# A change to a kernel

A Trainium2 kernel in raw Bass. Each change is traced through the code before it is run; then its result is given, and at the end why.

## The inputs

From the reference program:

~~~python
kernel_name = 'mk_seq_postln_d1_jaxref_r4_79ec0b'
_drawn_inputs = setup_inputs
def setup_inputs(seed: int=0):
    np.random.seed(seed)
    _w = jnp.asarray
    def _L0_attn_setup():
        import jax, jax.numpy as jnp
        import numpy as np
        H = 16
        DK = 128
        DV = 128
        M = 64
        EPS = 1e-05
        CLAMP = 32.0
        ROPE_BASE = 10000.0
        def _rope(x, cos, sin):
            x1, x2 = jnp.split(x, 2, axis=-1)
            return jnp.concatenate([x1 * cos - x2 * sin, x2 * cos + x1 * sin], axis=-1)
        key = jax.random.key(seed)
        ks = jax.random.split(key, 9)
        B, T, D = (1, 512, 512)
        sc = 0.02
        return {'hidden_states': jax.random.normal(ks[0], (B, T, D), jnp.float32), 'Wq': jax.random.normal(ks[1], (H * DK, D), jnp.float32) * sc, 'Wk': jax.random.normal(ks[2], (H * DK, D), jnp.float32) * sc, 'Wv': jax.random.normal(ks[3], (H * DV, D), jnp.float32) * sc, 'Wg': jax.random.normal(ks[4], (H * DV, D), jnp.float32) * sc, 'Wo': jax.random.normal(ks[5], (D, H * DV), jnp.float32) * sc, 'Ws1': jax.random.normal(ks[6], (16, D), jnp.float32) * sc, 'Ws2': jax.random.normal(ks[7], (H * M, 16), jnp.float32) * sc, 'bs2': jnp.zeros((H * M,), jnp.float32), 'g_norm_weight': jnp.ones((DV,), jnp.float32)}
    _L0_attn_in = _L0_attn_setup()
    def _L0_ffn_setup():
        import jax, jax.numpy as jnp
        import numpy as np
        key = jax.random.key(seed)
        k1, k2, k3, k4 = jax.random.split(key, 4)
        B, S, D_IN, D_OUT = (4, 1024, 512, 512)
        x = jax.random.normal(k1, (B, S, D_IN), dtype=jnp.float32)
        weight = jax.random.normal(k2, (D_OUT, D_IN), dtype=jnp.float32) * 0.02
        scale_weight = jax.random.uniform(k3, (D_OUT,), dtype=jnp.float32, minval=0.5, maxval=1.5)
        bias = jax.random.normal(k4, (D_OUT,), dtype=jnp.float32) * 0.02
        return {'x': x, 'weight': weight, 'scale_weight': scale_weight, 'bias': bias}
    _L0_ffn_in = _L0_ffn_setup()
    _d = {'L0_attn_hidden_states': _L0_attn_in['hidden_states'], 'L0_attn_Wq': _L0_attn_in['Wq'], 'L0_attn_Wk': _L0_attn_in['Wk'], 'L0_attn_Wv': _L0_attn_in['Wv'], 'L0_attn_Wg': _L0_attn_in['Wg'], 'L0_attn_Wo': _L0_attn_in['Wo'], 'L0_attn_Ws1': _L0_attn_in['Ws1'], 'L0_attn_Ws2': _L0_attn_in['Ws2'], 'L0_attn_bs2': _L0_attn_in['bs2'], 'L0_attn_g_norm_weight': _L0_attn_in['g_norm_weight'], 'L0_ffn_weight': _L0_ffn_in['weight'], 'L0_ffn_scale_weight': _L0_ffn_in['scale_weight'], 'L0_ffn_bias': _L0_ffn_in['bias']}
    _x0 = _d['L0_attn_hidden_states']
    _d['L0_attn_hidden_states'] = jax.random.normal(jax.random.fold_in(jax.random.key(seed), 1), (4, 512, 512), dtype=_x0.dtype)
    del _x0
    return _d
def setup_inputs(seed=0):
    import zlib
    import numpy as np
    out = dict(_drawn_inputs(seed))
    spreads = {'L0_attn_bs2': (0.0, 0.8), 'L0_attn_g_norm_weight': (1.0, 0.2)}
    factors = {'L0_attn_Wq': 8.0,
     'L0_attn_Wk': 8.0,
     'L0_attn_Ws1': 8.0,
     'L0_attn_Ws2': 8.0,
     'L0_ffn_bias': 3.39}
    for name, (base, spread) in spreads.items():
        noise = np.random.default_rng([zlib.crc32(name.encode()), seed]).standard_normal(out[name].shape)
        drawn = base * np.exp(spread * noise) if base else spread * noise
        out[name] = jnp.asarray(drawn.astype(out[name].dtype))
    for name, factor in factors.items():
        out[name] = (out[name] * factor).astype(out[name].dtype)
    return out
~~~

## The kernel

This version passes the check below. Parts that the changes do not touch are left out, as marked.

~~~python
from contextlib import ExitStack
import concourse.bass as bass
from concourse import mybir
P = 128
BATCH, T, D = 4, 512, 512
HEADS, DK, DV, M = 16, 128, 128, 64
RANK = 16
HG = 4
GROUPS = HEADS // HG
CB = T // P
CHUNKS = BATCH * CB
STEPS = GROUPS * CHUNKS
KT = D // P
F = HG * DK
H = HG * M
CLAMP, EPS = 32.0, 1e-5
SCALE = DK ** -0.5
WQ, WK, WV, WG, WO = range(5)
# ... lines 19 to 30 left out
def gated_slot_attention_block(nc, hs_cols, hs_rows, w_groups, ws1, small_in, ffn_w, ffn_scale, ffn_bias, out):
    with ExitStack() as ctx:
        def sb(name, cols, dt=F32):
            return ctx.enter_context(nc.sbuf_tensor(name, [P, cols], dt))
        def bank(name):
            return ctx.enter_context(nc.psum_tensor(name, [P, 512], F32))
        def sem(name):
            return ctx.enter_context(nc.semaphore(name))
        x_dram = nc.dram_tensor("x_scratch", (1 + CHUNKS + STEPS, P, D), F32, kind="Internal").ap()
# ... lines 40 to 42 left out
        wo_hi, wo_lo = sb("wo_hi", HG * D, F32R), sb("wo_lo", HG * D, F32R)
# ... lines 44 to 50 left out
        o_blocks, oT_raw = o_turning[:, 0:F], o_turning[:, F:2 * F]
        ws2_raw = o_turning[:, :]
        ones = sb("ones", P)
        minus_half = sb("minus_half", HG)
# ... lines 55 to 67 left out
        qT, kT = [[sb(f"{n}{s}", HG * 2 * P) for s in range(2)] for n in ("qT", "kT")]
# ... lines 69 to 71 left out
        enzT = sb("enzT", H)
        cumsT = [sb(f"cumsT{s}", H) for s in range(2)]
        ok_max, p_sum, sum_sq = sb("ok_max", HG), sb("p_sum", HG), sb("sum_sq", HG)
        eps_sum, var, rms = sb("eps_sum", HG), sb("var", HG), sb("rms", HG)
# ... lines 76 to 78 left out
        oT_hi, oT_lo = oT[:, 0:F], oT[:, F:2 * F]
        last_oT_hi, last_oT_lo = u_all[:, 0:F], u_all[:, F:2 * F]
        ws2_low = oT
        part = [sb(f"part{s}", D) for s in range(2)]
        bank_qv, bank_kg, bank_t, bank_a, bank_c, bank_e = [
            bank(n) for n in ("bank_qv", "bank_kg", "bank_t", "bank_a", "bank_c", "bank_e")]
# ... lines 85 to 105 left out
        def quarters(t):
            return [t[:, D * s:D * s + D] for s in range(LAST)]
        x_row, x1, x1T_hi, x1T_lo = [quarters(t) for t in (w_raw[1], w_raw[0], w_hi[2], w_lo[2])]
        x1_bias, y_row, z = [[t[:, :] for t in four] for four in (
            (qT[0][:, 0:D], kv[0][:, 0:D], kv[1][:, 0:D], qT[0][:, D:2 * D]), (kT[0][:, 0:D], kv[0][:, D:2 * D], kv[1][:, D:2 * D], w2_and_sq), (gate[0], gate[1], masked, rope_a))]
        banks_T, banks_ffn = (bank_c, bank_e, bank_a, bank_s), (bank_qv, bank_kg, bank_t, bank_o)
        def bank_g(n):
            return bank_qv if n == 2 else bank_kg
# ... lines 114 to 119 left out
        const_in, ws1_in, ws2_in, scale_in = sem("const_in"), sem("ws1_in"), sem("ws2_in"), sem("scale_in")
        part_in = [sem(f"part_in{s}") for s in range(2)]
        first_in = [[sem(f"first_in{m}_{k}") for k in range(KT)] for m in range(4)]
        first_hs_in = sem("first_hs_in")
        first_hi_made, first_lo_made = sem("first_hi_made"), sem("first_lo_made")
        stored = [sem(f"stored{s}") for s in range(2)]
        hs_in = [sem(f"hs_in{s}") for s in range(2)]
        w_in = [sem(f"w_in{s}") for s in range(2)]
        halves_set, ones_set, ws2_made = sem("halves_set"), sem("ones_set"), sem("ws2_made")
        u_mm, u_hi_made, u_made = sem("u_mm"), sem("u_hi_made"), sem("u_made")
        ws1_hi_made, ws1_lo_made = sem("ws1_hi_made"), sem("ws1_lo_made")
        hs_hi_made, hs_lo_made = sem("hs_hi_made"), sem("hs_lo_made")
        w_hi_made, wq_lo_made, wk_lo_made, wv_lo_made, wg_lo_made, wo_hi_made, wo_lo_made = [
            sem(n) for n in ("w_hi_made", "wq_lo_made", "wk_lo_made", "wv_lo_made", "wg_lo_made", "wo_hi_made",
                             "wo_lo_made")]
        q_mm, k_mm, v_mm, g_mm, s_mm, out_mm = [sem(n) for n in ("q_mm", "k_mm", "v_mm", "g_mm", "s_mm", "out_mm")]
        a_mm, okT_mm, w2_mm, o_mm, states_mm, sT_mm = [
            sem(n) for n in ("a_mm", "okT_mm", "w2_mm", "o_mm", "states_mm", "sT_mm")]
        pT_mm, ok_mm, oT_mm, s1_mm = [sem(n) for n in ("pT_mm", "ok_mm", "oT_mm", "s1_mm")]
        s1_made, k_states_made = sem("s1_made"), sem("k_states_made")
        q_turned, q_summed, k_turned, k_summed = [sem(n) for n in ("q_turned", "q_summed", "k_turned", "k_summed")]
        v_made, states_made, a_masked, w2_masked = [
            sem(n) for n in ("v_made", "states_made", "a_masked", "w2_masked")]
        th_made, gate_made, s_clipped, es_made, sT_clipped, esT_made, cumsT_made = [
            sem(n) for n in ("th_made", "gate_made", "s_clipped", "es_made", "sT_clipped", "esT_made", "cumsT_made")]
        o_blocks_made, o_blocks_out, oT_in = [sem(n) for n in ("o_blocks_made", "o_blocks_out", "oT_in")]
        k_blocks_made, k_blocks_out, k_in = [sem(n) for n in ("k_blocks_made", "k_blocks_out", "k_in")]
        ok_scaled, ok_maxed, ok_shifted, prob_made, prob_summed, pT_made = [
            sem(n) for n in ("ok_scaled", "ok_maxed", "ok_shifted", "prob_made", "prob_summed", "pT_made")]
        o_squared, sq_summed, eps_scaled, var_made, rms_made, o_gated_made, o_norm_made = [
            sem(n) for n in ("o_squared", "sq_summed", "eps_scaled", "var_made", "rms_made", "o_gated_made",
                             "o_norm_made")]
        oT_hi_made, oT_lo_made, part_made = sem("oT_hi_made"), sem("oT_lo_made"), sem("part_made")
        bias_in, wf_scaled_made, wf_hi_made, wf_lo_made = [
            sem(n) for n in ("bias_in", "wf_scaled_made", "wf_hi_made", "wf_lo_made")]
        x_in = [sem(f"x_in{s}") for s in range(LAST)]
        z_out = [sem(f"z_out{s}") for s in range(LAST)]
        norm_sems = [[sem(f"{name}_{what}_made") for what in
                      ("stats", "mean_var", "var_eps", "neg_mean", "rstd", "shift", "rows")]
                     for name in ("first", "second")]
        biased_made, x1T_mm, x1T_hi_made, x1T_lo_made, ffn_mm, y_made = [
            sem(n) for n in ("biased_made", "x1T_mm", "x1T_hi_made", "x1T_lo_made", "ffn_mm", "y_made")]
        LOOP_STORES = [STEPS // 2, STEPS // 2]
# ... lines 163 to 166 left out
        def blocks(ap):
            return ap.rearrange("p (h b x) -> p h b x", h=HG, x=32)
        def blocks_first(ap):
            return ap.rearrange("p (b h x) -> p h b x", h=HG, x=32)
        def of_chunk(pair, j):
            buffer, e = pair_of(j)
            return pair[buffer][:, :].rearrange("p (h e t) -> p h e t", h=HG, e=2)[:, :, e, :]
# ... lines 174 to 179 left out
        def carried(u, c):
            return u * (CB - 1) + (c + 1)
        def all_steps_in_line(body):
            for u in range(GROUPS * BATCH):
                g, b = divmod(u, BATCH)
                last = b == BATCH - 1
                changes = last and g < GROUPS - 1
                for c in range(CB):
                    body(u, g, b, c, changes, CB if changes or not last else CB - 1 - c)
        SLOT = {WQ: 1, WK: 0, WV: 1, WG: 0, WO: 0}
# ... lines 190 to 193 left out
        def next_raw_in(m, g):
            return g * 3 + (2 if m == WK else 3) if m in (WK, WG) else g * 2 + (1 if m == WQ else 2)
# ... lines 196 to 200 left out
        second_ropes = (k_blocks[:, :], part[1][:, :])
# ... lines 202 to 225 left out
        def per_block(ap):
            return ap.rearrange("p (h a x) -> p h a x", h=HG, x=32)
        def turned_blocks(ap):
            return ap.rearrange("p (a h x) -> p h a x", h=HG, x=32)
        def per_head(ap, n=HG):
            return ap.rearrange("p (h x) -> p h x", h=n)
        def over_heads(ap, n=HG):
# ... lines 233 to 251 left out
        def _(sp):
# ... lines 253 to 269 left out
            for k in range(KT):
                load_first(WV, k)
            sp.dma_start(ws2_raw, small_in[:, TABLE_COLS:]).then_inc(ws2_in, 16)
            for k in range(KT):
                load_first(WG, k)
# ... lines 275 to 284 left out
            def load_row(j, s):
                sp.dma_start(x_row[s], x_dram[j + (1 + STEPS)]).then_inc(x_in[s], 16)
# ... lines 287 to 299 left out
            def load_o(j):
                sp.wait_ge(o_blocks_out, 64 * j)
                sp.dma_start(oT_raw, o_dram).then_inc(oT_in, 16)
# ... lines 303 to 311 left out
            def step(u, g, b, c, last, left):
                if left == CB - 1:
                    sp.dma_start(w_raw[1][:, :], ffn_w).then_inc(w_in[1], 16)
                    sp.wait_ge(hs_lo_made, STEPS)
                    sp.dma_start(scale_row[:, :], ffn_scale.partition_broadcast(P)).then_inc(scale_in, 16)
                if left == 1:
# ... lines 318 to 321 left out
                if not left:
                    sp.wait_ge(k_summed, STEPS)
                    sp.dma_start(bias_row[:, :], ffn_bias.partition_broadcast(P)).then_inc(bias_in, 16)
                i = done(u, c)
                if i + 4 <= STEPS:
# ... lines 327 to 329 left out
                if c == 0 and last:
# ... lines 331 to 339 left out
                if c == 2 and last:
                    sp.wait_ge(wq_lo_made, g + 1)
                    load_w(WV, g + 1)
                if i > 1:
                    load_o(i - 1)
                if c == 2 and last:
                    sp.wait_ge(wk_lo_made, g + 1)
                    load_w(WG, g + 1)
# ... lines 348 to 350 left out
                if c == 3 and last:
                    sp.wait_ge(wg_lo_made, g + 1)
                    load_w(WO, g + 1)
                if left and c != CB - 2:
# ... lines 355 to 360 left out
            store_part(STEPS - 1)
            store_part(STEPS)
# ... lines 363 to 371 left out
        def _(pool):
# ... lines 373 to 379 left out
            def q_sum(n, parts=ropes):
                pair, half = half_of(n)
                pool.wait_ge(q_turned, n)
                pool.tensor_tensor(qT[pair % 2][:, F * half:F * half + F], parts[0], parts[1], ALU.add
                                   ).then_inc(q_summed, 1)
            def k_sum(n, parts=ropes):
                pair, half = half_of(n)
                pool.wait_ge(k_turned, n)
                pool.tensor_tensor(kT[pair % 2][:, F * half:F * half + F], parts[0], parts[1], ALU.add
                                   ).then_inc(k_summed, 1)
            def low_part(m, n, made, sums):
                pool.wait_ge(cumsT_made, 2 * sums)
                pool.wait_ge(w_hi_made, n)
                for k in range(KT):
                    cols = slice(F * k, F * k + F)
                    piece = pool.tensor_tensor(w_lo[m][:, cols], w_raw[SLOT[m]][:, cols], w_hi[m][:, cols].bitcast(F32),
                                               ALU.subtract)
                piece.then_inc(made, 1)
            def scale_ffn(sums):
# ... lines 399 to 401 left out
                for k in range(KT):
                    cols = slice(D * k, D * k + D)
                    pool.tensor_tensor(w_raw[1][:, cols], w_raw[1][:, cols], scale_row[:, :], ALU.mult
                                       ).then_inc(wf_scaled_made, 1)
            def split_ffn(sums):
                pool.wait_ge(cumsT_made, 2 * sums)
                pool.wait_ge(wf_hi_made, 1)
                for k in range(KT):
                    cols = slice(D * k, D * k + D)
                    piece = pool.tensor_tensor(wf_lo[:, cols], w_raw[1][:, cols], wf_hi[:, cols].bitcast(F32), ALU.subtract)
                piece.then_inc(wf_lo_made, 1)
            hs_split(1)
            hs_split(2)
# ... lines 415 to 422 stand in the diff
                if there:
                    pool.wait_ge(norm_sems[FIRST][ROWS], j + 1)
                    pool.tensor_tensor(x1_bias[slot], x1[slot], bias_row[:, :], ALU.add).then_inc(biased_made, 1)
                for which, lag in ((FIRST, 0), (SECOND, 4)):
                    j, slot, there = staged(t, s, lag)
                    if there:
                        var_eps, rstd = norms[which][VAR_EPS][slot], norms[which][RSTD][slot]
                        pool.wait_ge(norm_sems[which][VAR_EPS], j + 1)
                        pool.tensor_tensor(rstd[:, :], var_eps[:, :], minus_half[:, 0:1], ALU.pow
                                           ).then_inc(norm_sems[which][RSTD], 1)
# ... lines 433 to 439 left out
            def step(u, g, b, c, last, left):
# ... lines 441 to 443 left out
                if i + 2 <= STEPS:
                    q_sum(i + 2)
                if c % 2 and i + 4 <= STEPS:
                    hs_split(i + 3)
                if i + 2 <= STEPS:
                    k_sum(i + 2)
                if c % 2 and i + 4 <= STEPS:
                    hs_split(i + 4)
                if left:
                    if last and c == 1:
                        low_part(WK, g * 4 + 2, wk_lo_made, i + 1)
                    if last and c == 2:
                        low_part(WV, g * 4 + 3, wv_lo_made, i + 1)
                    if left == CB - 1:
                        scale_ffn(i + 1)
                    if left == CB - 2:
                        split_ffn(i + 1)
                    if left == 1:
# ... lines 462 to 468 left out
            o_norm(STEPS)
            last_phase(pool, 4, tick)
        @block.scalar
        def _(act):
            def copy(dst, src, scale=1.0):
                return act.activation(dst, src, ACT.Copy, scale=scale)
            def u_hi(n, chunks=1):
# ... lines 476 to 478 left out
                cols = slice(0, P * chunks)
                act.activation(u_rounded[:, cols], u_acc[:, cols], ACT.Identity, bias=one_row
                               ).then_inc(u_hi_made, chunks)
                copy(u_scaled[:, cols], u_acc[:, cols], u_of_own).then_inc(u_hi_made, chunks)
# ... lines 483 to 501 left out
            def exp_sT(pair):
                turned = esT[pair % 2][:, :]
                act.wait_ge(sT_clipped, pair + 1)
                act.activation(turned, turned, ACT.Exp).then_inc(esT_made, 1)
# ... lines 506 to 520 left out
            first_hi(WV)
            act.wait_ge(ws2_in, 16)
            ws2_hi(0, H)
            first_hi(WG)
            hs_split(3)
            from_bank(all_v(0), per_block(bank_qv[:, :]), v_mm, 1, v_made)
# ... lines 527 to 531 left out
            from_bank(all_v(1), per_block(bank_c[:, :]), v_mm, 2, v_made)
# ... lines 533 to 558 left out
            def step(u, g, b, c, last, left):
                i, n = done(u, c), done(u, c, 1)
                if c % 2 and i + 4 <= STEPS:
                    hs_split(i + 3)
                if not left:
# ... lines 564 to 566 left out
                if c == 1 and b == 0:
                    if g:
                        act.wait_ge(out_mm, i - 2)
                    act.wait_ge(w_in[0], wo_in(g) * 16)
                    copy(wo_hi[:, :], w_raw[0][:, :], gn).then_inc(wo_hi_made, 1)
                if last and c == 1:
                    act.wait_ge(q_mm, i + 2)
                    w_split(WQ, next_raw_in(WQ, g))
                if left == CB - 2:
                    act.wait_ge(wf_scaled_made, KT)
                    act.wait_ge(q_mm, STEPS)
                    copy(wf_hi[:, :], w_raw[1][:, :]).then_inc(wf_hi_made, 1)
                if last and c == 1:
                    act.wait_ge(k_mm, i + 2)
                    w_split(WK, next_raw_in(WK, g))
                def k_states():
                    from_bank(state_of(states, 0), state_of(bank_c, 0), states_mm, carried(u, c), k_states_made)
# ... lines 584 to 587 left out
                if not left:
                    tick(2, 2)
                def round_oT():
                    if i == 2:
                        act.wait_ge(ws2_made, 6)
                    if i > 2:
                        act.wait_ge(out_mm, i - 2)
                    if i > 1:
                        from_bank(per_block(oT_hi), turned_blocks(oT_raw), oT_in, 16 * (i - 1), oT_hi_made)
                if left:
                    exp_s((c + 1) % 2, n)
                    if i > 1:
# ... lines 600 to 605 stand in the diff
                    tick(0, 0)
                    rows(FIRST, 1, 1, x_row[1], x1[1])
# ... lines 608 to 614 stand in the diff
                    w_split(WG, next_raw_in(WG, g))
                if has_state(c):
                    if i == 1:
                        k_states()
                    from_bank(s1[:, :], s1_acc, s1_mm, carried(u, c), s1_made)
                    act.wait_ge(w2_mm, i)
# ... lines 621 to 626 stand in the diff
            all_steps_in_line(step)
            from_bank(last_oT_hi, bank_o[:, :], oT_mm, 1, oT_hi_made)
            turned_x1(3, 3)
            tick(4, 0, turn=False)
            last_phase(act, 4, tick, begin=5, before=2 * LAST)
        @block.vector
        def _(dve):
            def minus_hi(dst, src, hi):
                return dve.tensor_tensor(dst, src, hi.bitcast(F32), ALU.subtract)
            def u_lo(n, chunks=1):
                dve.wait_ge(u_hi_made, 2 * n)
                cols = slice(0, P * chunks)
                dve.scalar_tensor_tensor(u_all[:, P * (n - chunks):P * n], u_rounded[:, cols].bitcast(F32), u_of_hi,
                                         u_scaled[:, cols], ALU.mult, ALU.add).then_inc(u_made, chunks)
# ... lines 641 to 649 left out
            def rotate(n, bank_in, turned, parts):
# ... lines 651 to 655 left out
                for to, off in ((slice(0, 64), slice(64, P)), (slice(64, P), slice(0, 64))):
                    last = dve.tensor_tensor(parts[1][to, :].rearrange(two_heads, h=2),
                                             bank_in[off, :].rearrange(two_heads, h=2),
                                             sin_t[to, at].unsqueeze(1).broadcast_to([64, 2, 2 * P]), ALU.mult)
                last.then_inc(turned, 1)
# ... lines 661 to 665 left out
            def rotate_k(n, bank_in, summed, before, parts=ropes):
                dve.wait_ge(k_mm, n)
                dve.wait_ge(summed, before)
                rotate(n, bank_in, k_turned, parts)
            def low_half(m, n, made, half):
                dve.wait_ge(w_hi_made, n)
                cols = slice(KT * F // 2 * half, KT * F // 2 * (half + 1))
                part_made = minus_hi(w_lo[m][:, cols], w_raw[SLOT[m]][:, cols], w_hi[m][:, cols])
                if half:
                    part_made.then_inc(made, 1)
            def wo_low_half(g, half):
                dve.wait_ge(wo_hi_made, g + 1)
                cols = slice(HG * D // 2 * half, HG * D // 2 * (half + 1))
                dve.scalar_tensor_tensor(wo_lo[:, cols], w_raw[0][:, cols], gn, wo_hi[:, cols].bitcast(F32),
                                         ALU.mult, ALU.subtract).then_inc(wo_lo_made, 1)
            def lo(dst, src, hi, hi_made, n, made):
                dve.wait_ge(hi_made, n)
                minus_hi(dst, src, hi).then_inc(made, 1)
# ... lines 684 to 691 left out
                dve.wait_ge(th_made, n)
                dve.scalar_tensor_tensor(gate[slot][:, :], gate[slot][:, :], 1.0, bank_g(n)[:, :], ALU.add, ALU.mult
                                         ).then_inc(gate_made, 1)
            def sum_es(slot, n, first):
                dve.wait_ge(esT_made, (n - 1) // 2 + 1)
                if first and n == 1:
                    dve.wait_ge(ones_set, 1)
                for r in range(2):
                    initial = 0.0 if first else cumsT[1 - slot][:, P * r + P - 1:P * r + P]
                    cols = slice(P * r, P * r + P)
                    dve.tensor_tensor_scan(cumsT[slot][:, cols], ones[:, :], esT_of(n, r), initial, ALU.mult, ALU.add
                                           ).then_inc(cumsT_made, 1)
            def invert_sums(slot, n):
                dve.wait_ge(cumsT_made, 2 * n)
                dve.reciprocal(enzT[:, :], cumsT[slot][:, :])
            def mask_a(n):
                dve.wait_ge(a_mm, n)
                dve.tensor_tensor(per_head(masked[:, :]), per_head(bank_a[:, :]), over_heads(keep), ALU.mult
                                  ).then_inc(a_masked, 1)
            def add_part(j, bank_out):
                dve.wait_ge(out_mm, j)
                dve.wait_ge(part_in[j % 2], parts_of(j) * 16)
                dve.tensor_tensor(part[j % 2][:, :], bank_out[:, :], part[j % 2][:, :], ALU.add
                                  ).then_inc(part_made, 1)
            def turn_k_blocks(j, n):
                dve.wait_ge(k_summed, 2 * ((j - 1) // 2) + 2)
                if n > 1:
                    dve.wait_ge(k_blocks_out, 64 * (n - 1))
                dve.transpose(blocks_first(k_blocks[:, :]),
# ... lines 721 to 727 left out
                dve.transpose(blocks_first(o_blocks), blocks(o_gated[:, :])).then_inc(o_blocks_made, 1)
            def mask_w2(n):
                dve.wait_ge(w2_mm, n)
                dve.tensor_tensor(by_parity(w2_and_sq), paired(0),
                                  keep.unsqueeze(1).unsqueeze(1).broadcast_to([P, 2, 2, P]), ALU.mult
                                  ).then_inc(w2_masked, 1)
            first_lo(WQ)
            first_lo(WK)
            dve.wait_ge(const_in, 16)
            rotate_q(1, bank_qv, q_summed, 0)
            rotate_q(2, bank_a, q_summed, 0, second_ropes)
# ... lines 739 to 746 stand in the diff
            dve.wait_ge(ws1_hi_made, 1)
            minus_hi(ws1_of(1), ws1_tiles(), ws1_of(0)).then_inc(ws1_lo_made, 1)
            sum_es(0, 1, True)
            make_gate(0, 1)
            invert_sums(0, 1)
            mask_a(1)
            turn_k_blocks(1, 1)
            first_lo(WG)
            def stats(which, slot, row):
                dve.bn_stats(norms[which][STATS][slot][:, :], row).then_inc(norm_sems[which][STATS], 1)
            def mean_var(which, slot):
# ... lines 758 to 765 left out
            def x1T_split(j, slot):
                lo(x1T_lo[slot], banks_T[slot][:, :], x1T_hi[slot], x1T_hi_made, j + 1, x1T_lo_made)
            def tick(t, s, split=True):
# ... lines 769 to 781 left out
                    dve.wait_ge(norm_sems[FIRST][STATS], first[0] + 1)
                if second[2]:
                    dve.wait_ge(norm_sems[SECOND][STATS], second[0] + 1)
                if middle[2] and split:
                    j, slot, _ = middle
                    x1T_split(j, slot)
                for which, (j, slot, there) in ((FIRST, first), (SECOND, second)):
                    if there:
                        mean_var(which, slot)
                for which, (j, slot, there) in ((FIRST, first), (SECOND, second)):
                    if there:
# ... lines 793 to 808 stand in the diff
                    wo_low_half(g, 0)
                if last and c == 1:
                    low_half(WQ, g * 4 + 1, wq_lo_made, 0)
                if last and c == 3:
                    low_half(WG, g * 4 + 4, wg_lo_made, 1)
                if has_low_rank(i):
                    u_lo(i + 3, 2)
                if i + 2 <= STEPS:
                    rotate_k(i + 2, bank_kg, q_summed, i + 2)
                dve.wait_ge(ok_mm, i)
                dve.tensor_reduce(ok_max[:, :], per_head(ok_acc), AX.X, ALU.max).then_inc(ok_maxed, 1)
# ... lines 820 to 822 left out
                if not left:
                    tick(2, 2, split=False)
                if left:
# ... lines 826 to 828 left out
                dve.wait_ge(prob_summed, i)
                dve.scalar_tensor_tensor(eps_sum[:, :], p_sum[:, :], 4 * EPS, p_sum[:, :], ALU.mult, ALU.mult
                                         ).then_inc(eps_scaled, 1)
                if left and c % 2:
                    clip_turned((n - 1) // 2)
                if left and c != CB - 2:
                    turn_k_blocks(n, state_no(n))
                if c == 1 and b == 0:
                    wo_low_half(g, 1)
                if last and c == 1:
                    low_half(WQ, g * 4 + 1, wq_lo_made, 1)
# ... lines 840 to 856 stand in the diff
                dve.tensor_tensor(by_parity(o_gated[:, :]), paired(1), by_parity(gate[c % 2]), ALU.mult
                                  ).then_inc(o_gated_made, 1)
                dve.tensor_reduce(sum_sq[:, :], per_head(w2_and_sq[:, :]), AX.X, ALU.add).then_inc(sq_summed, 1)
                dve.wait_ge(sq_summed, i)
                dve.wait_ge(eps_scaled, i)
                dve.scalar_tensor_tensor(var[:, :], sum_sq[:, :], 4.0 / DV, eps_sum[:, :], ALU.mult, ALU.add
# ... lines 863 to 871 stand in the diff
            tick(4, 0, split=False)
            last_oT()
            add_part(STEPS - 1, bank_a)
            tick(5, 1)
            add_part(STEPS, bank_e)
            last_phase(dve, 4, tick, begin=6, before=2 * LAST)
        @block.tensor
        def _(pe):
            def product(dst, lhs, rhs, start=True, stop=True, **kw):
                for n, (x, y) in enumerate(((lhs[0], rhs[0]), (lhs[0], rhs[1]), (lhs[1], rhs[0]))):
                    mm = pe.matmul(dst, x, y, start=start and n == 0, stop=stop and n == 2, **kw)
                return mm
            def cols(pair, a, n):
                return tuple(t[:, a:a + n] for t in pair)
            def chunk_tile(j, k):
                buffer, e = pair_of(j)
                return cols((hs_hi[buffer], hs_lo[buffer]), 2 * P * k + P * e, P)
            def project_turned(m, n, dst, first_lows=None):
                pair, half = half_of(n)
                for k in range(KT):
                    if first_lows is not None:
                        pe.wait_ge(first_lo_made, first_lows + k + 1)
                    hi, lo = cols((hs_hi[pair % 2], hs_lo[pair % 2]), 2 * P * k, 2 * P)
                    for x in range(2):
# ... lines 896 to 899 left out
                        pe.matmul(out_cols, w_hi[m][:, w_cols], lo, start=False, stop=False, skip_group_check=True)
# ... lines 901 to 903 left out
            def project(m, dst, j):
                for k in range(KT):
                    mm = product(dst[:, :], chunk_tile(j, k),
                                 cols((w_hi[m], w_lo[m]), F * k, F), start=k == 0, stop=k == KT - 1)
                return mm
# ... lines 909 to 923 left out
            def scores(n):
                pe.wait_ge(k_summed, 2 * ((n - 1) // 2) + 2)
                pe.wait_ge(q_summed, 2 * ((n - 1) // 2) + 2)
                for h in range(HG):
# ... lines 928 to 930 left out
            def low_rank_pair(n):
                pair, _ = half_of(n)
                for k in range(KT):
                    hi, lo = cols((hs_hi[pair % 2], hs_lo[pair % 2]), 2 * P * k, 2 * P)
                    pe.matmul(u_acc, ws1_split[:, P * k:P * k + P], hi, start=k == 0, stop=False,
                              skip_group_check=True)
                    mm = pe.matmul(u_acc[0:64, :], ws1_split[:, P * k:P * k + 64], lo, start=False,
# ... lines 938 to 965 left out
            for warm_up in range(8):
                pe.matmul(bank_t[:, 0:P], ones[:, :], ones[:, :], start=True, stop=True)
            pe.wait_ge(first_hs_in, 16)
            first_queries((bank_qv, bank_a))
# ... lines 970 to 975 left out
            project_turned(WK, 2, bank_c).then_inc(k_mm, 1)
            pe.wait_ge(const_in, 16)
            pe.wait_ge(q_turned, 1)
            first_project(WV, bank_qv).then_inc(v_mm, 1)
# ... lines 980 to 984 left out
            first_project(WG, bank_kg).then_inc(g_mm, 1)
# ... lines 986 to 988 left out
            pe.wait_ge(first_lo_made, KT * WV + KT)
            project(WV, bank_c, 2).then_inc(v_mm, 1)
            def ffn(j, slot):
                pe.wait_ge(x1T_lo_made, j + 1)
                for k in range(KT):
                    mm = product(banks_ffn[slot][:, :], cols((x1T_hi[slot], x1T_lo[slot]), P * k, P),
                                 cols((wf_hi, wf_lo), D * k, D), start=k == 0, stop=k == KT - 1)
                mm.then_inc(ffn_mm, 1)
            def turn_x1(j, slot):
                pe.wait_ge(norm_sems[FIRST][ROWS], j + 1)
                for k in range(KT):
                    mm = pe.transpose(banks_T[slot][:, P * k:P * k + P], x1[slot][:, P * k:P * k + P], ident)
                mm.then_inc(x1T_mm, 1)
            def tick(t, s):
# ... lines 1003 to 1006 left out
                if there:
                    turn_x1(j, slot)
            def step(u, g, b, c, last, left):
                i, n = done(u, c), done(u, c, 1)
                now, nxt = c % 2, (c + 1) % 2
                w_set = (g * 4 + 8) if last and c == CB - 1 else g * 4 + 4
                if i + 2 <= STEPS:
                    pair, _ = half_of(i + 2)
                    pe.wait_ge(hs_hi_made, 2 * pair + 2)
                    pe.wait_ge(hs_lo_made, 2 * pair + 2)
                    pe.wait_ge(v_made, i)
                    if last and c == 2:
                        pe.wait_ge(w_hi_made, g * 4 + 1)
                        pe.wait_ge(wq_lo_made, g + 1)
                    if i == 1:
                        pe.wait_ge(first_lo_made, KT * WQ + KT)
# ... lines 1023 to 1028 stand in the diff
                        pe.wait_ge(o_gated_made, i - 1)
# ... lines 1030 to 1038 stand in the diff
                    pe.wait_ge(s1_made, carried(u, c - 1))
                for h in range(HG):
                    head = slice(P * h, P * h + P)
                    mm = pe.matmul(okT_of(h), es[now][:, M * h:M * h + M], masked[:, head], start=h < 2,
                                   stop=c == 0, skip_group_check=True)
                if c:
                    for h in range(HG):
                        mm = pe.matmul(okT_of(h), s1[:, M * h:M * h + M], head_of(qT, i, h), start=False, stop=True,
                                       skip_group_check=True)
                mm.then_inc(okT_mm, 1)
                def add_states():
                    pe.wait_ge(es_made, i)
                    pe.wait_ge(k_in, 16 * carried(u, c))
                    if i == 1:
                        pe.wait_ge(v_made, 2)
                    for h in range(HG):
                        acc = bank_c[64 * (h % 2):64 * (h % 2) + 64, 2 * P * (h // 2):2 * P * (h // 2) + 2 * P]
                        mm = pe.matmul(acc.rearrange("m (e a x) -> m e a x", e=2, x=32),
                                       es[now][:, M * h:M * h + M], both_of(now, h),
                                       start=c == 0 and h < 2, stop=True, skip_group_check=True)
# ... lines 1059 to 1067 stand in the diff
                        pe.wait_ge(k_turned, i + 1)
                    if last and c == 2:
                        pe.wait_ge(w_hi_made, g * 4 + 2)
                        pe.wait_ge(wk_lo_made, g + 1)
                    if i == 1:
                        pe.wait_ge(first_lo_made, KT * WK + KT)
                    project_turned(WK, i + 2, bank_kg).then_inc(k_mm, 1)
                pe.wait_ge(ok_scaled, i)
                if has_low_rank(i):
                    pe.wait_ge(u_hi_made, 2 * (i + 3))
                for r in range(2):
                    mm = pe.transpose(ok_acc[:, P * r:P * r + P], okT[:, P * r:P * r + P], ident)
                mm.then_inc(ok_mm, 1)
                if not left:
                    pe.wait_ge(wf_lo_made, 1)
                    ffn(0, 0)
                if left:
                    if last and c == CB - 1:
                        pe.wait_ge(ws2_made, 6)
                    u_cols = slice(P * (i % CHUNKS), P * (i % CHUNKS) + P)
                    of_group = g + 1 if last and c == CB - 1 else g
                    pe.matmul(slots_acc, u_all[:, u_cols], ws2_part[:, of_group * H:of_group * H + H], start=True,
                              stop=True).then_inc(s_mm, 1)
                    if c % 2:
                        turned_logits(n, of_group)
                    if i + 2 <= STEPS:
                        pe.wait_ge(q_turned, i + 2)
                    else:
                        pe.wait_ge(v_made, i)
# ... lines 1097 to 1114 stand in the diff
                    elif i + 2 <= STEPS:
                        pe.wait_ge(k_turned, i + 2)
                    else:
                        pe.wait_ge(gate_made, i)
                    if last and c == CB - 1:
                        pe.wait_ge(w_hi_made, g * 4 + 4)
                        pe.wait_ge(wg_lo_made, g + 1)
                    if i == 1:
                        pe.wait_ge(first_lo_made, KT * WG + KT)
                    project(WG, bank_g(n), n).then_inc(g_mm, 1)
# ... lines 1125 to 1127 left out
                for r in range(2):
                    mm = pe.transpose(bank_t[:, P * r:P * r + P], prob[:, P * r:P * r + P], ident)
# ... lines 1130 to 1132 left out
                if left:
                    scores(n)
                if has_state(c):
                    pe.wait_ge(k_states_made, carried(u, c))
# ... lines 1137 to 1139 left out
                    mm.then_inc(s1_mm, 1)
                pe.wait_ge(pT_made, i)
                pe.wait_ge(esT_made, (i - 1) // 2 + 1)
                if left:
                    pe.wait_ge(s_clipped, n)
                for h in range(HG):
                    rows, at = slice(64 * (h % 2), 64 * (h % 2) + 64), slice(P * (h // 2), P * (h // 2) + P)
                    mm = pe.matmul(w2_of(h), esT_of(i, h // 2)[rows, :], pT[rows, at], start=True, stop=True)
                if c:
                    for h in range(HG):
                        rows, at = slice(64 * (h % 2), 64 * (h % 2) + 64), slice(P * (h // 2), P * (h // 2) + P)
# ... lines 1151 to 1159 stand in the diff
                    head = slice(P * h, P * h + P)
# ... lines 1161 to 1166 stand in the diff
            ffn(2, 2)
            pe.wait_ge(o_norm_made, STEPS)
            for h in range(HG):
                mm = pe.transpose(bank_o[:, P * h:P * h + P], o_gated[:, P * h:P * h + P], ident)
            mm.then_inc(oT_mm, 1)
            turn_x1(3, 3)
            def last_out(j, dst, split):
                pe.wait_ge(oT_lo_made, j)
                for h in range(HG):
                    mm = product(dst[:, :], cols(split, P * h, P), cols((wo_hi, wo_lo), D * h, D),
                                 start=h == 0, stop=h == HG - 1)
                mm.then_inc(out_mm, 1)
            last_out(STEPS - 1, bank_a, (oT_hi, oT_lo))
            last_out(STEPS, bank_e, (last_oT_hi, last_oT_lo))
            turn_x1(4, 0)
            ffn(3, 3)
            pe.wait_ge(part_made, STEPS)
            turn_x1(5, 1)
            last_phase(pe, 2, tick, begin=6, before=2 * LAST)
def kernel(**inputs):
# ... lines 1187 to 1191 left out
    hs = arr("L0_attn_hidden_states").reshape(CHUNKS, P, D)
# ... lines 1193 to 1195 left out
    wo = arr("L0_attn_Wo").reshape(D, GROUPS, HG, DV).transpose(1, 3, 2, 0).reshape(GROUPS, P, HG * D)
# ... lines 1197 to 1227 left out
    arrays = {
# ... lines 1229 to 1233 left out
        "ffn_w": arr("L0_ffn_weight").reshape(D, KT, P).transpose(2, 1, 0).reshape(P, KT * D),
# ... lines 1235 to 1240 left out
    out = nc.dram_tensor("out", (CHUNKS, P, D), F32, kind="ExternalOutput").ap()
    gated_slot_attention_block(nc, *args, out)
    result = run_bass_kernel_spmd(nc, [arrays], core_ids=[0])
    return result.results[0]["out"].reshape(BATCH, T, D)
~~~

## The check

Each version is built for the chip and then run in the instruction-level simulator with its race detector on. The run must end, and the outputs must be finite and agree with the reference within bounds. A version can fail by a data race, a semaphore race, a deadlock, NaN or inf, wrong values, a read of memory that it has not written, or a refusal by the build. The simulator fills memory that was never written with NaN and refuses most reads of bytes that still belong to an earlier tile.

## Change 1, to the kernel above

~~~diff
--- before.py
+++ after.py
@@ -415,8 +415,8 @@
             q_sum(1)
             q_sum(2, second_ropes)
             k_sum(1)
+            k_sum(2, second_ropes)
             hs_split(3)
-            k_sum(2, second_ropes)
             hs_split(4)
             def tick(t, s):
                 j, slot, there = staged(t, s, 2)
@@ -600,6 +600,8 @@
                         from_bank(all_v((c + 1) % 2), per_block(bank_qv[:, :]), v_mm, n, v_made)
                 if left and c % 2:
                     exp_sT((n - 1) // 2)
+                if last and c >= 2:
+                    round_oT()
                 if last and c == 2:
                     w_split(WV, next_raw_in(WV, g))
                 if left == 1:
@@ -608,7 +610,8 @@
                 if c % 2 and i + 4 <= STEPS:
                     hs_split(i + 4)
                 if left:
-                    round_oT()
+                    if left != 1 and not (last and c >= 2):
+                        round_oT()
                     act.wait_ge(g_mm, n)
                     act.activation(gate[(c + 1) % 2][:, :], bank_g(n)[:, :], ACT.Tanh, scale=0.5).then_inc(th_made, 1)
                 if last and c == 2:
@@ -621,6 +624,8 @@
                     copy(state_of(states, 1), state_of(bank_c, 1)).then_inc(states_made, 1)
                 act.wait_ge(o_mm, i)
                 act.activation(by_parity(w2_and_sq[:, :]), paired(1), ACT.Square).then_inc(o_squared, 1)
+                if left == 1:
+                    round_oT()
                 if not left:
                     tick(3, 3)
                     round_oT()
@@ -739,8 +744,8 @@
             u_lo(2, 2)
             rotate_k(1, bank_kg, q_summed, 1)
             ws2_lo(0, H, 2)
+            rotate_k(2, bank_c, q_summed, 2, second_ropes)
             first_lo(WV, 0, 2)
-            rotate_k(2, bank_c, q_summed, 2, second_ropes)
             clip(1)
             clip_turned(0)
             first_lo(WV, 2, 4)
@@ -793,16 +798,16 @@
                         norm_factors(which, j, slot)
             def step(u, g, b, c, last, left):
                 i, n = done(u, c), done(u, c, 1)
-                if i > 2:
+                if i > 2 and left:
                     add_part(i - 2, bank_t)
-                if last and c == 3:
-                    low_half(WG, g * 4 + 4, wg_lo_made, 0)
                 if i + 2 <= STEPS:
                     rotate_q(i + 2, bank_qv, k_summed, i + 1)
                 if not left:
                     x1T_split(0, 0)
                 dve.wait_ge(okT_mm, i)
                 dve.scalar_tensor_tensor(okT, okT_acc, SCALE, enzT[:, :], ALU.mult, ALU.mult).then_inc(ok_scaled, 1)
+                if not left:
+                    add_part(i - 2, bank_t)
                 if i > 1:
                     turn_blocks(i - 1)
                 if c == 1 and b == 0:
@@ -840,17 +845,24 @@
                 if left == 1:
                     tick(0, 0)
                     tick(1, 1)
+                def lo_oT():
+                    lo(per_block(oT_lo), turned_blocks(oT_raw), per_block(oT_hi), oT_hi_made, i - 1, oT_lo_made)
+                if last and c == 2:
+                    lo_oT()
                 dve.wait_ge(pT_mm, i)
                 dve.tensor_tensor(pT[:, :], bank_t[:, 0:H], enzT[:, :], ALU.mult).then_inc(pT_made, 1)
-                if i > 1 and left:
-                    lo(per_block(oT_lo), turned_blocks(oT_raw), per_block(oT_hi), oT_hi_made, i - 1, oT_lo_made)
+                if i > 1 and left and left != 1 and not (last and c == 2):
+                    lo_oT()
                 if left:
                     make_gate((c + 1) % 2, n)
                     sum_es((c + 1) % 2, n, c == CB - 1)
                 mask_w2(i)
                 if left:
                     mask_a(n)
-                    invert_sums((c + 1) % 2, n)
+                    if left != 1:
+                        invert_sums((c + 1) % 2, n)
+                    if last and c == 2:
+                        low_half(WG, g * 4 + 4, wg_lo_made, 0)
                 else:
                     tick(3, 3)
                 dve.wait_ge(o_squared, i)
@@ -863,9 +875,12 @@
                                          ).then_inc(var_made, 1)
                 if i == 1:
                     ws2_lo(H, GROUPS * H, 5)
+                if left == 1:
+                    lo_oT()
+                    invert_sums((c + 1) % 2, n)
                 if not left:
                     x1T_split(2, 2)
-                    lo(per_block(oT_lo), turned_blocks(oT_raw), per_block(oT_hi), oT_hi_made, i - 1, oT_lo_made)
+                    lo_oT()
             all_steps_in_line(step)
             def last_oT():
                 lo(last_oT_lo, bank_o[:, :], last_oT_hi, oT_hi_made, STEPS, oT_lo_made)
@@ -1023,6 +1038,9 @@
                     if i == 2:
                         pe.wait_ge(gate_made, 2)
                     project_turned(WQ, i + 2, bank_qv).then_inc(q_mm, 1)
+                if left == 1:
+                    pe.wait_ge(v_made, i)
+                    project(WV, bank_qv, n).then_inc(v_mm, 1)
                 if has_low_rank(i):
                     pe.wait_ge(ws1_lo_made, 1)
                     if i > 1:
@@ -1030,9 +1048,6 @@
                     low_rank_pair(i + 2)
                 if i > 1:
                     pe.wait_ge(o_gated_made, i - 1)
-                if not left:
-                    pe.wait_ge(states_made, carried(u, c - 1))
-                    turn_x1(0, 0)
                 pe.wait_ge(a_masked, i)
                 if c:
                     pe.wait_ge(states_made, carried(u, c - 1))
@@ -1059,9 +1074,17 @@
                     mm.then_inc(states_mm, 1)
                 if has_state(c) and i > 1:
                     add_states()
+                def project_out(j):
+                    if c == 1 and b == 0:
+                        pe.wait_ge(wo_hi_made, g + 1)
+                        pe.wait_ge(wo_lo_made, g * 2 + 2)
+                    pe.wait_ge(oT_lo_made, j)
+                    for h in range(HG):
+                        mm = product(bank_t[:, :], cols((oT_hi, oT_lo), P * h, P), cols((wo_hi, wo_lo), D * h, D),
+                                     start=h == 0, stop=h == HG - 1)
+                    mm.then_inc(out_mm, 1)
                 if not left:
-                    pe.wait_ge(esT_made, STEPS // 2)
-                    turn_x1(1, 1)
+                    project_out(i - 2)
                 if i + 2 <= STEPS:
                     pe.wait_ge(gate_made, i)
                     if i <= 2:
@@ -1097,18 +1120,8 @@
                     if last and c == CB - 1:
                         pe.wait_ge(w_hi_made, g * 4 + 3)
                         pe.wait_ge(wv_lo_made, g + 1)
-                    if i > 1:
+                    if i > 1 and left != 1:
                         project(WV, bank_qv, n).then_inc(v_mm, 1)
-                def project_out():
-                    if c == 1 and b == 0:
-                        pe.wait_ge(wo_hi_made, g + 1)
-                        pe.wait_ge(wo_lo_made, g * 2 + 2)
-                    if i > 1:
-                        pe.wait_ge(oT_lo_made, i - 1)
-                        for h in range(HG):
-                            mm = product(bank_t[:, :], cols((oT_hi, oT_lo), P * h, P), cols((wo_hi, wo_lo), D * h, D),
-                                         start=h == 0, stop=h == HG - 1)
-                        mm.then_inc(out_mm, 1)
                 if left:
                     if i == 1:
                         pe.wait_ge(q_turned, 3)
@@ -1151,9 +1164,12 @@
                         mm = pe.matmul(o_of(h), pT[rows, at], s2_of(h), start=False, stop=False,
                                        skip_group_check=True)
                 mm.then_inc(w2_mm, 1)
-                if left:
-                    project_out()
-                else:
+                if left == 1:
+                    pe.wait_ge(states_made, carried(u, c))
+                    turn_x1(0, 0)
+                elif left and i > 1:
+                    project_out(i - 1)
+                elif not left:
                     turn_x1(2, 2)
                 pe.wait_ge(w2_masked, i)
                 for h in range(HG):
@@ -1161,6 +1177,10 @@
                     mm = pe.matmul(o_of(h).rearrange("t (a x) -> t a x", x=32), w2_and_sq[:, head], v_of(now, h), start=False, stop=True,
                                    skip_group_check=True)
                 mm.then_inc(o_mm, 1)
+                if left == 1:
+                    pe.wait_ge(s1_made, carried(u, c))
+                    pe.wait_ge(esT_made, STEPS // 2)
+                    turn_x1(1, 1)
             all_steps_in_line(step)
             ffn(1, 1)
             pe.wait_ge(part_made, STEPS - 2)
~~~

### Trace

1. Hunks in order.
- Pool prologue: `k_sum(2, second_ropes)` moves ahead of `hs_split(3)`.
- ACT: `round_oT()` moves early for `last and c >= 2`, and after the Square for `left == 1`.
- DVE prologue: `rotate_k(2, bank_c, ...)` moves ahead of `first_lo(WV, 0, 2)`.
- DVE step: `add_part(i - 2, bank_t)` moves after `ok_scaled` when `not left`. WG half 0 moves from c=3 to c=2. `lo_oT` moves early at `last and c == 2` and to the tail at `left == 1`, where `invert_sums` (enzT) also goes.
- PE: V(64) goes early into bank_qv at `left == 1`. `turn_x1(0,0)` (bank_c) and `turn_x1(1,1)` (bank_e) move from step 64 to step 63. `project_out(62)` moves from step 63 to early step 64.

2. Loop values. With 64 steps, `left` is 4 except in the last batch of the last group: i=61,62,63,64 give left=3,2,1,0 with c=0,1,2,3. So `left == 1` is only i=63, n=64.

3. Prologue: can the moved k_sum/rotate_k pair block? rotate_k(2) waits k_mm 2 and q_summed 2. PE issues `project_turned(WK, 2, bank_c)` before its WV work, so it does not need `first_lo(WV, ...)`. Pool's q_sum(2) and k_sum(1) precede k_sum(2). On the printed lines there is no cycle; PE lines 970 to 975 are left out.

4. WG half 0 at c=2. It waits w_hi_made g*4+4, which comes from ACT `w_split(WG, ...)` after `act.wait_ge(g_mm, n)`. PE is therefore done with the old w_lo[WG] for n before DVE overwrites it. The SP load of WG waits only wk_lo_made g+1, produced by Pool at c=1. wg_lo_made is still incremented once, by half 1 at c=3. Closed.

5. Early round_oT at a group change. It waits out_mm i-2, issued by PE in step i-1, and oT_in 16*(i-1), which follows DVE's turn_blocks(i-1) after ok_scaled in step i. None of that needs a later ACT instruction in the printed code. The early lo_oT writes oT_lo after add_part(i-2) has waited out_mm i-2, so PE's old read is finished.

6. Counts around the end. Step 62 does project_out(61). Step 63 does none. Step 64 does project_out(62), waiting oT_lo_made 62, given by DVE's tail of step 63. ACT round_oT in step 63 waits out_mm 61; in step 64 it waits out_mm 62. The DVE add_part(62) waits out_mm 62, which PE issues after okT(64), and DVE has already served that okT. The later ok_max completes after add_part on the FIFO Vector queue, and prob follows from ok_max, so bank_t is read before the pT transposes write it. No deadlock and no bank_t overlap.

7. V(64) early: `pe.wait_ge(v_made, i)` with i=63 means ACT has emptied V(63) from bank_qv. The buffer all_v(1) held chunk 62, whose PE readers precede on PE's ordered matmul stream. Closed.

8. turn_x1(0,0) into bank_c at step 63 waits states_made carried(u,2), the same value it used at step 64, and ACT makes it after w2_mm, already issued. ROWS 1 comes from ACT's earlier tick. turn_x1(1,1) into bank_e waits s1_made carried(u,2) and esT_made 32. The slot logits are covered by s_clipped 64. The old code put this transpose after okT(64) with no ok_scaled wait between, so okT_acc cannot be in bank_e without that older version racing. The bank map itself is left out.

9. enzT at the end of step 63: what orders the reciprocal before its reader? The writer is `dve.reciprocal(enzT[:, :], cumsT[slot][:, :])`, with no increment. The reader is step 64's `dve.scalar_tensor_tensor(okT, okT_acc, SCALE, enzT[:, :], ...)`, also on DVE. The Trainium skill (VectorE, the DRAIN section) says the drain does not make a same-engine read-after-write safe; a semaphore is what AWS's compiler wants, though one intervening op removed the staleness measured.

10. The usual path is ordered: invert_sums is followed by the sum_sq reduce with `then_inc(sq_summed, 1)` and `dve.wait_ge(sq_summed, i)`. That waits for a later DVE instruction, and with it the reciprocal. In the prologue, mask_a(1) follows invert_sums(0, 1), and okT_mm 1 depends on a_masked 1. Both are semaphore chains.

11. The new i=63 order on DVE is mask_a(64), w2_and_sq work, sq_summed wait, var, lo_oT(62), reciprocal. In step 64, add_part and rotate_q are absent before okT. x1T_split(0,0) waits x1T_hi_made 1, which stems from PE's turn in step 63. Then okT waits okT_mm 64. PE's waits for that are o_gated_made 63, a_masked 64, states_made and s1_made. Every DVE increment among them precedes the reciprocal. oT_lo_made 62 also precedes it, and is waited only after okT.

12. Could x1T_split serve as the missing link? It increments x1T_lo_made, but DVE never waits on that before okT, and PE's ffn(0,0) comes after ok_mm. So the write of enzT and the read in okT have only queue order, with a single instruction between. Elsewhere the code puts a wait on such pairs (cumsT_made, eps_scaled, STATS), which agrees with queue order not being accepted as completion order.

13. Weighing. Semaphore counts and bank hand-overs close on the printed lines. The exposed place is the enzT read-after-write from step 63 to step 64, which lost the sq_summed wait. A race detector that requires completion ordering should report it; one that accepts DVE queue order would let it through. Values would likely be right either way, so a data race is the forecast first failure.

Verdict before the run: it fails with a data race (chance of passing: 30 in 100).

### Result

The version failed with a data race.

~~~text
RaceCondition: Single-core race (core 0)
READ(enzT) without proper synchronization with prior op WRITE(enzT) which is DVE instruction #1718, but this READ is only synchronized with DVE instructions through #1715.
Prior Instruction I-7304 : DVE Reciprocal wait:S[cumsT_made]>=128 out=[dt.float32@enzT_set:[[256, 128], [1, 256]]] in=[dt.float32@cumsT1_set:[[256, 128], [1, 256]]] 
Current Instruction I-7308 : DVE TensorScalarPtr wait:S[okT_mm]>=64 out=[dt.float32@okT_set:[[256, 128], [1, 256]]] in=[dt.float32@bank_wo_set+256:[[1024, 128], [1, 256]], 0.08838834764831845, dt.float32@enzT_set:[[256, 128], [1, 256]]] op0=AluOpType.mult reverse0=False op1=AluOpType.mult reverse1=False apply_transpose=False is_tensor_scalar_addr=False is_scalar_tensor_tensor=True is_tensor_tensor_scan=False negate_second_output=False  update:S[ok_scaled]++1
~~~

## Why change 1 failed

Another version passed the same check. Against the failing version:

~~~diff
--- before.py
+++ after.py
@@ -135,6 +135,7 @@
         q_mm, k_mm, v_mm, g_mm, s_mm, out_mm = [sem(n) for n in ("q_mm", "k_mm", "v_mm", "g_mm", "s_mm", "out_mm")]
         a_mm, okT_mm, w2_mm, o_mm, states_mm, sT_mm = [
             sem(n) for n in ("a_mm", "okT_mm", "w2_mm", "o_mm", "states_mm", "sT_mm")]
+        enzT_made = sem("enzT_made")
         pT_mm, ok_mm, oT_mm, s1_mm = [sem(n) for n in ("pT_mm", "ok_mm", "oT_mm", "s1_mm")]
         s1_made, k_states_made = sem("s1_made"), sem("k_states_made")
         q_turned, q_summed, k_turned, k_summed = [sem(n) for n in ("q_turned", "q_summed", "k_turned", "k_summed")]
@@ -708,7 +709,7 @@
                                            ).then_inc(cumsT_made, 1)
             def invert_sums(slot, n):
                 dve.wait_ge(cumsT_made, 2 * n)
-                dve.reciprocal(enzT[:, :], cumsT[slot][:, :])
+                dve.reciprocal(enzT[:, :], cumsT[slot][:, :]).then_inc(enzT_made, 1)
             def mask_a(n):
                 dve.wait_ge(a_mm, n)
                 dve.tensor_tensor(per_head(masked[:, :]), per_head(bank_a[:, :]), over_heads(keep), ALU.mult
@@ -804,6 +805,8 @@
                     rotate_q(i + 2, bank_qv, k_summed, i + 1)
                 if not left:
                     x1T_split(0, 0)
+                if not left:
+                    dve.wait_ge(enzT_made, i)
                 dve.wait_ge(okT_mm, i)
                 dve.scalar_tensor_tensor(okT, okT_acc, SCALE, enzT[:, :], ALU.mult, ALU.mult).then_inc(ok_scaled, 1)
                 if not left:
~~~

The change moves `invert_sums((c + 1) % 2, n)` at `left == 1` (i = 63, n = 64) to the end of the Vector step, after `lo_oT()`. The message's `wait:S[cumsT_made]>=128` is 2 × 64, so the write is this reciprocal. Its reader is the `okT` op of step 64, `wait:S[okT_mm]>=64`.

Before the change, `dve.wait_ge(sq_summed, i)` covered a later Vector op and so the reciprocal too. Now the sum, `var`, `lo_oT` and the reciprocal come in that order. If each is one instruction, they are #1715 to #1718, likely why coverage stops at #1715. PE's inputs to okT(64), such as `a_masked` 64, were signalled earlier. `x1T_split(0, 0)` lies between, but its increment is not waited before the read.

`.then_inc(enzT_made, 1)` with `dve.wait_ge(enzT_made, i)` removes the fault: the prologue makes count 1 and each n adds one, so 64 requires the reciprocal of n = 64. This is a real completion wait.

The deciding rule is in the message and in the Trainium skill (VectorE, DRAIN): queue order does not cover a same-engine read-after-write. Chip harm is unclear, since the skill measured that one intervening op removed the staleness, and here one intervenes; not run.

The trace in hindsight. Steps 9 to 13 decided it: they name the reciprocal of step 63 and the `okT` read of step 64, as the message does, and add the lost `sq_summed` wait and the unconsumed `x1T_lo_made`, which the message does not name. The doubt left in step 13, whether the checker accepts Vector queue order, is settled: it does not. Steps 3 and 8 rested partly on left-out lines (PE's first projections, the bank map). The passing version keeps those moves and passes the simulator, so no fault showed there.

To carry over. When an op without an increment is moved to the end of a loop step, look for a semaphore wait that covers it, or a later Vector op, between it and its next reader on the same Vector queue, since the wait that used to cover it may now come before it.
